# A change to a kernel

A Trainium2 kernel in raw Bass. Each change is traced through the code before it is run; then its result is given, and at the end why.

## The inputs

From the reference program:

~~~python
kernel_name = 'mk_macaron_d2_jaxref_r8_693ff9'
~~~

The reference program's inputs, by name, type and shape:

~~~text
L0_attn_hidden_states: float32 [4, 1024, 128]
L0_attn_in_proj_w: float32 [512, 128]
L0_attn_out_proj_w: float32 [128, 256]
L0_attn_conv_w_f: float32 [256, 4]
L0_attn_conv_b_f: float32 [256]
L0_attn_x_proj_w_f: float32 [40, 256]
L0_attn_dt_proj_w_f: float32 [256, 8]
L0_attn_dt_proj_b_f: float32 [256]
L0_attn_A_log_f: float32 [256, 16]
L0_attn_D_f: float32 [256]
L0_attn_conv_w_r: float32 [256, 4]
L0_attn_conv_b_r: float32 [256]
L0_attn_x_proj_w_r: float32 [40, 256]
L0_attn_dt_proj_w_r: float32 [256, 8]
L0_attn_dt_proj_b_r: float32 [256]
L0_attn_A_log_r: float32 [256, 16]
L0_attn_D_r: float32 [256]
L0_ffn_Wr1: float32 [128, 32]
L0_ffn_br1: float32 [32]
L0_ffn_Wr2: float32 [32, 8]
L0_ffn_br2: float32 [8]
L0_ffn_Ws1: float32 [128, 512]
L0_ffn_bs1: float32 [512]
L0_ffn_Ws2: float32 [512, 128]
L0_ffn_bs2: float32 [128]
L0_ffn_We1: float32 [8, 128, 512]
L0_ffn_be1: float32 [8, 512]
L0_ffn_We2: float32 [8, 512, 128]
L0_ffn_be2: float32 [8, 128]
L1_attn_w_in: float32 [384, 128]
L1_attn_b_in: float32 [384]
L1_attn_w_out: float32 [128, 128]
L1_attn_b_out: float32 [128]
L1_ffn_w1_w: float32 [512, 128]
L1_ffn_w1_s: float32 [512]
L1_ffn_w2_w: float32 [512, 128]
L1_ffn_w2_s: float32 [512]
L1_ffn_h1_w: float32 [512, 512]
L1_ffn_h1_s: float32 [512]
L1_ffn_h2_w: float32 [512, 512]
L1_ffn_h2_s: float32 [512]
L1_ffn_w3_w: float32 [128, 512]
L1_ffn_w3_s: float32 [128]
~~~

## The kernel

This version passes the check below. Parts that the changes do not touch are left out, as marked.

~~~python
from contextlib import ExitStack
import numpy as np
import concourse.bass as bass
from concourse import mybir
F32 = mybir.dt.float32
F32R = mybir.dt.float32r
ACT = mybir.ActivationFunctionType
ALU = mybir.AluOpType
AX = mybir.AxisListType.X
P = 128
NBATCH, SEQ = 4, 1024
TOKENS = NBATCH * SEQ
TILES = TOKENS // P
BLK = 512
NBLK = TOKENS // BLK
TPB = BLK // P
EPS = 1e-5
def wait(eng, sem, value):
    if not isinstance(value, int) or value > 0:
        eng.wait_ge(sem, value)
class Chain:
    def __init__(self, eng, sem, base=0):
        self.eng, self.sem, self.base, self.n = eng, sem, base, 0
    def step(self, ins):
        self.n += 1
        ins.then_inc(self.sem, 1)
        return ins
    def join(self):
        wait(self.eng, self.sem, self.base + self.n)
# ... lines 30 to 32 left out
    def sb(self, name, shape, dt=F32):
        return self.ctx.enter_context(self.nc.sbuf_tensor(f"{self.tag}_{name}", shape, dt))
    def ps(self, name, shape, dt=F32):
        return self.ctx.enter_context(self.nc.psum_tensor(f"{self.tag}_{name}", shape, dt))
    def sem(self, name):
        s = self.ctx.enter_context(self.nc.semaphore(f"{self.tag}_{name}"))
        self.sems.append(s)
        return s
# ... lines 41 to 49 left out
        last = dve.bn_stats(stats[:, t, :], x_tile(t))
# ... lines 51 to 54 left out
        last = dve.bn_aggr(mv[:, t, :], stats[:, t, :])
    return last
def moe_ffn(nc, tag, x, ident, w):
# ... lines 58 to 61 left out
    with ExitStack() as ctx:
        ph = Phase(nc, ctx, tag)
        sb, sem = ph.sb, ph.sem
# ... lines 65 to 83 left out
        xn = sb("xn", [P, TPB, P])
        xh, xl = sb("xh", [P, 2, BLK], F32R), sb("xl", [P, 2, BLK], F32R)
# ... lines 86 to 97 left out
        mx, sm, rs, top1, cm, top2, dd, tt, t1, wa, wb = map(g1, (
            "mx", "sm", "rs", "top1", "cm", "top2", "dd", "tt", "t1", "wa", "wb"))
# ... lines 100 to 109 left out
        s_pre = sem("pre")
# ... lines 111 to 113 left out
        s_xn = sem("xn")
        s_xT = sem("xT")
        s_xh, s_xl = sem("xh"), sem("xl")
        s_r1p, s_r1 = sem("r1p"), sem("r1")
        s_lg = sem("lg")
        s_gch = sem("gch")
# ... lines 120 to 130 left out
        s_aT, s_x = sem("aT"), sem("x")
        pieces = [(kind, j) for j in range(JOBS) for kind in (0, 1)]
        with nc.Block() as block:
# ... lines 134 to 294 left out
            def _(dve):
# ... lines 296 to 300 left out
                def normalize(b):
                    wait(dve, s_rstd, b + 1)
                    wait(dve, s_xT, b)
                    for t in range(TPB):
                        last = dve.tensor_scalar(xn[:, t, :], x[:, bass.ds((b * TPB + t) * P, P)],
                                                 mv[:, t, 0:1], rstd[:, t:t + 1], ALU.subtract, ALU.mult)
                    last.then_inc(s_xn, 1)
# ... lines 308 to 369 left out
                def update(b):
                    wait(dve, s_aT, b + 1)
                    xb = x[:, bass.ds(b * BLK, BLK)]
                    dve.scalar_tensor_tensor(xb, T[:], 0.5, xb, ALU.mult, ALU.add).then_inc(s_x, 1)
# ... lines 374 to 380 left out
                def total(b, par):
                    wait(dve, s_dn, JOBS * (b + 1))
                    wait(dve, s_acc, 7 * (b + 1))
                    dve.scalar_tensor_tensor(accf[:], Y[:, (par + E) % 2, :], bs2[:], acc[:],
                                             ALU.add, ALU.add).then_inc(s_yc, 1)
# ... lines 386 to 421 left out
                GATE = {(0, 0): (15,), (0, 1): (16,), (0, 2): (17,), (1, 0): (18, 19), (1, 1): (20, 21),
# ... lines 423 to 487 left out
def ternary_ffn(nc, tag, x, ident, w):
    KC = 4
# ... lines 490 to 492 left out
    with ExitStack() as ctx:
        ph = Phase(nc, ctx, tag)
        sb, sem = ph.sb, ph.sem
        NW = 2 + KC + KC + 1
        wh, wl = sb("wh", [P, NW, 512], F32R), sb("wl", [P, NW, 512], F32R)
# ... lines 498 to 503 left out
        xn = sb("xn", [P, TPB, P])
        xh, xl = sb("xh", [P, 2, BLK], F32R), sb("xl", [P, 2, BLK], F32R)
# ... lines 506 to 508 left out
        U = ph.ps("U", [P, 4, BLK])
        Y = ph.ps("Y", [P, 2, BLK])
        T = ph.ps("T", [P, BLK])
# ... lines 512 to 515 left out
        s_gch = sem("gch")
        s_mv, s_ve, s_rstd, s_xn = sem("mv"), sem("ve"), sem("rstd"), sem("xn")
        s_xT, s_xh, s_xl = sem("xT"), sem("xh"), sem("xl")
# ... lines 519 to 523 left out
        s_aT, s_x = sem("aT"), sem("x")
# ... lines 525 to 557 left out
                def passes(out, piece, c, a, rhs_h, rhs_l, start, stop):
                    c = slice(c * P, (c + 1) * P)
                    pe.matmul(out, wh[:, piece, c], rhs_h, start=start, stop=False)
                    pe.matmul(out, wl[:, piece, c], rhs_h, start=False, stop=False)
                    return pe.matmul(out, wh[:, piece, c], rhs_l, start=False, stop=stop)
# ... lines 563 to 722 left out
                def update(i, a):
                    wait(dve, s_aT, 2 * i + a + 1)
                    xb = x[:, bass.ds((2 * i + a) * BLK, BLK)]
                    dve.scalar_tensor_tensor(xb, T[:], 0.5, xb, ALU.mult, ALU.add).then_inc(s_x, 1)
# ... lines 727 to 770 left out
def mamba(nc, tag, x, ident, w):
    NS = 16
    DBC = 2 * 2 * NS
    DBL = DBC + 8
    HALF = 2
    NCH = SEQ // BLK
    TPS = SEQ // P
    PADW = 3
    PAIRS = 2 * NS * NCH
    UNITS = PAIRS * HALF
    PRE = 2 + 8
    with ExitStack() as ctx:
        ph = Phase(nc, ctx, tag)
        sb, sem = ph.sb, ph.sem
# ... lines 785 to 791 left out
        wo = sb("wo", [P, HALF, P])
# ... lines 793 to 797 left out
        xn = sb("xn", [P, TPS, P])
        xh, xl = sb("xh", [P, SEQ], F32R), sb("xl", [P, SEQ], F32R)
# ... lines 800 to 805 left out
        RING = 4
# ... lines 807 to 814 left out
        Y = ph.ps("Y", [P, 4, BLK])
        Bp = ph.ps("Bp", [P, 2, BLK])
        Cp = ph.ps("Cp", [P, BLK])
        O = ph.ps("O", [P, BLK])
        s_ld, s_sel = sem("ld"), sem("sel")
        s_cst, s_aexp, s_pre = sem("cst"), sem("aexp"), sem("pre")
        s_mv, s_ve, s_rstd = sem("mv"), sem("ve"), sem("rstd")
        s_gch = sem("gch")
        s_xn, s_pp = sem("xn"), sem("pp")
        s_xh, s_xl = sem("xh"), sem("xl")
# ... lines 825 to 833 left out
        s_o, s_x = sem("o"), sem("x")
# ... lines 835 to 844 left out
        def chunk(c):
            return slice(c * BLK, (c + 1) * BLK)
        with nc.Block() as block:
# ... lines 848 to 998 left out
            def _(dve):
                dve.wait_ge(s_cst, 3)
                ch = Chain(dve, s_gch)
                for t in range(TILES):
                    last = dve.bn_stats(stats[:, t, :], x[:, t * P:(t + 1) * P])
                ch.step(last)
                ch.join()
                for t in range(TILES):
                    last = dve.bn_aggr(mv[:, t, :], stats[:, t, :])
# ... lines 1008 to 1015 left out
                CONV, SPLIT, SOFT, GATE = 3, 1, 4, 2
                PER = 4 * CONV + 2 * SPLIT + 4 * SOFT + 4 * GATE
                def batch(i):
                    ch = Chain(dve, s_gch, 1 + PER * i)
                    for t in range(TPS):
                        last = dve.tensor_scalar(xn[:, t, :], x[:, bass.ds((i * TPS + t) * P, P)],
# ... lines 1022 to 1028 left out
                    for k in range(4):
# ... lines 1030 to 1032 left out
                        for s in range(4):
                            off = PADW - s if d == 0 else PADW + s
                            src = xpad[:, h, off:off + SEQ]
# ... lines 1036 to 1038 left out
                            else:
                                ins = dve.scalar_tensor_tensor(cv[:, k % 2, :], src, tap, cv[:, k % 2, :],
# ... lines 1041 to 1046 left out
                    for d in range(2):
# ... lines 1048 to 1050 left out
                        dve.tensor_tensor(bcs[32:64, d, :], dbl[32:64, d, :],
                                          bcs[32:64, d, :].bitcast(F32), ALU.subtract).then_inc(s_bcs, 1)
# ... lines 1053 to 1068 left out
                    for g in range(UNITS):
                        d, n, c, h = units[g]
                        G, Q = i * UNITS + g, i * PAIRS + g // 2
                        wait(dve, s_B, Q + 1)
                        dve.tensor_tensor(bx[:, g % RING, :], u[:, d, h, chunk(c)], Bp[:, (g // 2) % 2, :],
                                          ALU.mult).then_inc(s_bx, 1)
# ... lines 1075 to 1091 left out
                    for c in range(NCH):
                        wait(dve, s_o, NCH * i + c + 1)
                        xb = x[:, bass.ds(i * SEQ + c * BLK, BLK)]
                        dve.tensor_tensor(xb, xb, O[:], ALU.add).then_inc(s_x, 1)
                def scan(i, g):
                    d, n, c, h = units[g]
                    G = i * UNITS + g
                    wait(dve, s_dA, G + 1)
                    wait(dve, s_bx, G + 1)
                    wait(dve, s_hc, G - RING + 1)
# ... lines 1102 to 1104 left out
                    else:
                        wait(dve, s_scan, G - 1)
                        prev = (g - 2) % RING
                        init = H[:, prev, BLK - 1:BLK] if d == 0 else H[:, prev, 0:1]
                    if d == 0:
                        dve.tensor_tensor_scan(H[:, s, :], dA[:, s, :], bx[:, s, :], init, ALU.mult, ALU.add)\
                           .then_inc(s_scan, 1)
                    else:
                        dve.tensor_tensor_scan(H[:, s, ::-1], dA[:, s, ::-1], bx[:, s, ::-1], init,
                                               ALU.mult, ALU.add).then_inc(s_scan, 1)
                batch(0)
                with dve.Fori(1, NBATCH) as i:
                    batch(i)
            @block.gpsimd
            def _(pool):
# ... lines 1120 to 1124 left out
                pool.tensor_scalar(veps[:], mv[:, :, 1], EPS, None, ALU.add).then_inc(s_ve, 1)
                pool.wait_ge(s_ve, 1)
                pool.tensor_tensor(rstd[:], veps[:], mhalf[:], ALU.pow).then_inc(s_rstd, 1)
                def batch(i):
                    for g in range(UNITS):
                        G, Q = i * UNITS + g, i * PAIRS + g // 2
                        wait(pool, s_scan, G + 1)
                        wait(pool, s_cb, Q + 1)
                        wait(pool, s_y, G - RING + 1)
                        pool.tensor_tensor(hc[:, g % RING, :], H[:, g % RING, :], cb[:, (g // 2) % RING, :],
                                           ALU.mult).then_inc(s_hc, 1)
                batch(0)
                with pool.Fori(1, NBATCH) as i:
                    batch(i)
        ph.clear()
def attention(nc, tag, x, ident, w):
    GROUPS, GH = 4, 4
    HD = 8
# ... lines 1143 to 1166 stand in the diff
        NW = 2 * GROUPS
        wst = sb("wst", [P, NW, P])
        wh, wl = sb("wh", [P, NW, P], F32R), sb("wl", [P, NW, P], F32R)
        wvs = sb("wvs", [P, GROUPS * GH * VW])
        wvh, wvl = sb("wvh", [P, GROUPS * GH * VW], F32R), sb("wvl", [P, GROUPS * GH * VW], F32R)
        vb = sb("vb", [P, GROUPS * GH * VW])
        bias, scale, low = sb("bias", [P, NW]), sb("scale", [P, NW]), sb("low", [P, NW])
        bsc = sb("bsc", [P, NW])
# ... lines 1175 to 1180 stand in the diff
        veps, rstd = sb("veps", [P, TILES]), sb("rstd", [P, TILES])
# ... lines 1182 to 1188 stand in the diff
        pt = sb("pt", [P, PR, BLK])
        ov = sb("ov", [P, NCH, BLK])
        rs = sb("rs", [P, TPB, GH])
        on = sb("on", [P, TPS, P])
        oT = sb("oT", [P, NCH, BLK])
        att, pos = sb("att", [P, BLK]), sb("pos", [P, BLK])
        W = ph.ps("W", [P, 5, BLK])
        PV = ph.ps("PV", [P, NCH, BLK])
        M = ph.ps("M", [P, BLK])
# ... lines 1198 to 1214 stand in the diff
        def chunk(c):
            return slice(c * BLK, (c + 1) * BLK)
        def tile(t):
# ... lines 1218 to 1225 stand in the diff
                for dst, src in LOADS:
                    sp.dma_start(dst, src).then_inc(s_ld, 16)
            @block.tensor
            def _(pe):
                def passes(out, ah, al, bh, bl):
# ... lines 1231 to 1346 stand in the diff
                    for j in range(GH):
                        u = v * GH + j
                        n = (i * GROUPS + g) * NT * GH + u
                        wait(act, s_T, n + 1)
# ... lines 1351 to 1387 stand in the diff
                ch = Chain(dve, s_gch)
                for t in range(TILES):
                    last = dve.bn_stats(stats[:, t, :], x[:, tile(t)])
                ch.step(last)
                ch.join()
                for t in range(TILES):
                    last = dve.bn_aggr(mv[:, t, :], stats[:, t, :])
                last.then_inc(s_mv, 1)
                dve.tensor_tensor(bsc[:], bias[:], scale[:], ALU.mult)
                dve.tensor_copy(idr[:], ident[:])
                dve.tensor_copy(mneg[:], mask[:]).then_inc(s_pre, 1)
# ... lines 1399 to 1493 stand in the diff
                pool.memset(V[:], 0.0).then_inc(s_cst, 1)
                pool.memset(mt[:], 0.0).then_inc(s_cst, 1)
                pool.memset(zero[:], 0.0).then_inc(s_cst, 1)
                pool.wait_ge(s_cst, 4)
                pool.wait_ge(s_mv, 1)
# ... lines 1499 to 1515 stand in the diff
                def mask_step(i, g, v):
                    wait(pool, s_exp, ((i * GROUPS + g) * NT + v + 1) * GH)
                    pool.tensor_tensor(spare[:, DIAG.index(v) % 4:DIAG.index(v) % 4 + 1], zero[:, 0, 0:1], zero[:, 0, 0:1],
                                       ALU.add)
# ... lines 1520 to 1536 stand in the diff
    with ExitStack() as ctx:
        x = ctx.enter_context(nc.sbuf_tensor("x", [P, (TILES + PAD) * P], F32))
        ident = ctx.enter_context(nc.sbuf_tensor("ident", [P, P], F32))
        s_load = ctx.enter_context(nc.semaphore("load"))
        s_store = ctx.enter_context(nc.semaphore("store"))
        x_tiles = x[:, 0:TOKENS].rearrange("p (t c) -> p t c", t=TILES)
        with nc.Block() as block:
            @block.sync
            def _(sp):
                sp.dma_start(x_tiles, hidden.rearrange("b (t p) c -> p (b t) c", p=P)).then_inc(s_load, 16)
                sp.dma_start(ident[:], identity).then_inc(s_load, 16)
                sp.wait_ge(s_load, 32)
            @block.gpsimd
            def _(pool):
                pool.memset(x[:, TOKENS:], 0.0)
        moe_ffn(nc, "m0", x, ident, moe)
        mamba(nc, "a0", x, ident, mam)
        moe_ffn(nc, "m1", x, ident, moe)
        ternary_ffn(nc, "t0", x, ident, tern)
        attention(nc, "a1", x, ident, att)
        ternary_ffn(nc, "t1", x, ident, tern)
        with nc.Block() as block:
            @block.sync
            def _(sp):
# ... lines 1561 to 1564 left out
def moe_layout(inp):
    g = lambda n: inp["L0_ffn_" + n]
    E, H, HID = g("be2").shape[0], g("Wr1").shape[1], g("Ws1").shape[1]
# ... lines 1568 to 1619 left out
def attention_layout(inp):
    g = lambda n: inp["L1_attn_" + n]
    w_in, b_in = g("w_in"), g("b_in")
    HEADS, HD, GH, ROWS = 16, 8, 4, 32
    GROUPS = HEADS // GH
    wqk = np.zeros((P, 2, GROUPS, GH, ROWS), np.float32)
    bqk, low = np.zeros((2, GROUPS, GH, ROWS), np.float32), np.zeros((2, GROUPS, GH, ROWS), np.float32)
    scale = np.ones((2, GROUPS, GH, ROWS), np.float32)
    for kind in range(2):
# ... lines 1629 to 1636 left out
    scale[0] = np.float32(1.0 / np.sqrt(HD))
# ... lines 1638 to 1640 left out
    cols = lambda a: a.reshape(2 * GROUPS, P).T
# ... lines 1642 to 1655 left out
        return nc.dram_tensor(name, a.shape, mybir.dt.from_np(a.dtype), kind="ExternalInput").ap()
# ... lines 1657 to 1664 left out
~~~

## The check

Each version is built for the chip and then run in the instruction-level simulator with its race detector on. The run must end, and the outputs must be finite and agree with the reference within bounds. A version can fail by a data race, a semaphore race, a deadlock, NaN or inf, wrong values, a read of memory that it has not written, or a refusal by the build. The simulator fills memory that was never written with NaN and refuses most reads of bytes that still belong to an earlier tile.

## Change 1, to the kernel above

~~~diff
--- before.py
+++ after.py
@@ -1143,24 +1143,78 @@
     ROWS = P // GH
     NCH, TPS = SEQ // BLK, SEQ // P
     VW = HD + 1
-    NPP = NCH + 2 * GROUPS * NCH + TPS // 2
+    GV = GH * VW
     PR = 2 * GH
     SU = [(t, c, j) for t in range(TPS) for c in range(t // TPB + 1) for j in range(GH)]
     STEPS = [(c, kt) for c in range(NCH) for kt in range(TPB * (c + 1))]
     NS, NT = len(SU), len(STEPS)
     SPS = NS // NT
     DIAG = [v for v, (c, kt) in enumerate(STEPS) if kt >= TPB * c]
-    def m_uses(g):
+    def slot_uses(stage, g):
+        if stage == "tail":
+            return {3: ("norm", -1, 3, 1), 4: ("oT", -1, 0, 0), 5: ("oT", -1, 0, 1),
+                    6: ("O", -1, 0, 0), 7: ("O", -1, 0, 1)}
         uses = {}
-        if 0 <= g < GROUPS:
-            uses[1], uses[9] = ("max", g, 1), ("norm", g, 0)
-        if 0 <= g - 1 < GROUPS:
-            uses[3] = ("norm", g - 1, 1)
-        if g + 1 < GROUPS:
-            uses[7] = ("max", g + 1, 0)
+        if stage == "pre":
+            uses.update({-7: ("xT", 0, 0, 0), -6: ("xT", 0, 0, 1), -5: ("Q", 0, 0, 0), -4: ("Q", 0, 0, 1),
+                         -3: ("K", 0, 0, 0), -2: ("K", 0, 0, 1), -1: ("V", 0, 0, 0)})
+        else:
+            uses[1], uses[9] = ("max", 0, g, 1), ("norm", 0, g, 0)
+            if g:
+                uses[3] = ("norm", 0, g - 1, 1)
+            elif stage != "first":
+                uses[3] = ("norm", -1, 3, 1)
+        if stage != "last" or g + 2 < GROUPS:
+            rel, n = (g + 2) // GROUPS, (g + 2) % GROUPS
+            uses.update({0: ("Q", rel, n, 0), 2: ("Q", rel, n, 1), 4: ("K", rel, n, 0), 5: ("K", rel, n, 1),
+                         6: ("V", rel, n, 0)})
+        if stage != "last" or g + 1 < GROUPS:
+            uses[7] = ("max", (g + 1) // GROUPS, (g + 1) % GROUPS, 0)
+        if stage in ("mid", "last"):
+            if g == 0:
+                uses[8], uses[10], uses[11] = ("oT", -1, 0, 0), ("oT", -1, 0, 1), ("O", -1, 0, 0)
+            if g == 1:
+                uses[8] = ("O", -1, 0, 1)
+        if stage in ("first", "mid") and g == 1:
+            uses[10], uses[11] = ("xT", 1, 0, 0), ("xT", 1, 0, 1)
         return uses
-    M_ORDER = [u for g in range(-1, GROUPS + 1) for _, u in sorted(m_uses(g).items())]
-    NM = len(M_ORDER)
+    SLOTS = {"pre": [-1], "first": [0, 1, 2, 3], "mid": [0, 1, 2, 3], "last": [0, 1, 2, 3], "tail": [0]}
+    LIST = {st: [(g, v, u) for g in gs for v, u in sorted(slot_uses(st, g).items())]
+            for st, gs in SLOTS.items()}
+    WEIGHT = {"M": lambda k: 1, "D": lambda k: k not in ("Q", "K", "oT"), "A": lambda k: k in ("Q", "K", "oT"),
+              "C": lambda k: {"norm": 1, "O": 3}.get(k, 0)}
+    def total(w, stage, keep=lambda g, v: True):
+        return sum(int(WEIGHT[w](u[0])) for g, v, u in LIST[stage] if keep(g, v))
+    def base(w, stage, i):
+        if stage == "pre":
+            return 0
+        n = total(w, "pre")
+        if stage == "first":
+            return n
+        n += total(w, "first") + (i - 1) * total(w, "mid")
+        return n if stage != "tail" else n - total(w, "mid") + total(w, "last")
+    def through(w, stage, i, g, v):
+        if g >= SLOTS[stage][0]:
+            return base(w, stage, i) + total(w, stage, lambda gg, vv: (gg, vv) <= (g, v))
+        prev = {"first": "pre", "mid": "mid", "last": "mid", "tail": "last"}[stage]
+        last = SLOTS[prev][-1]
+        return base(w, stage, i) - total(w, prev, lambda gg, vv: gg == last and vv > v)
+    def steps(stage):
+        return range(-7, NT) if stage == "pre" else range(8) if stage == "tail" else range(NT)
+    def has_exp(stage):
+        return stage not in ("pre", "tail")
+    def has_max(stage, g):
+        return stage != "tail" and not (stage == "last" and g + 1 == GROUPS)
+    def all_slots(slot, eng):
+        slot("pre", 0, -1)
+        for g in range(GROUPS):
+            slot("first", 0, g)
+        with eng.Fori(1, NBATCH - 1) as i:
+            for g in range(GROUPS):
+                slot("mid", i, g)
+        for g in range(GROUPS):
+            slot("last", NBATCH - 1, g)
+        slot("tail", NBATCH, 0)
     with ExitStack() as ctx:
         ph = Phase(nc, ctx, tag)
         sb, sem = ph.sb, ph.sem
@@ -1175,6 +1229,7 @@
         wo, bo = sb("wo", [P, P]), sb("bo", [P, P])
         mask = sb("mask", [P, P])
         idr, mneg = sb("idr", [P, P], F32R), sb("mneg", [P, P], F32R)
+        stk = sb("stk", [P, 2, BLK])
         mhalf, zero = sb("mhalf", [P, TILES]), sb("zero", [P, TPB, GH])
         spare = sb("spare", [P, 4])
         stats, mv = sb("stats", [P, TILES, 6]), sb("mv", [P, TILES, 2])
@@ -1182,7 +1237,7 @@
         xn = sb("xn", [P, TPS, P])
         xh, xl = sb("xh", [P, SEQ], F32R), sb("xl", [P, SEQ], F32R)
         qf, qh = sb("qf", [P, 2, BLK]), sb("qh", [P, 2, BLK], F32R)
-        QK = sb("QK", [P, 2, GROUPS, SEQ], F32R)
+        Q, K = sb("Q", [P, GROUPS * GH, SEQ], F32R), sb("K", [P, GROUPS, SEQ], F32R)
         V = sb("V", [P, TPS, GROUPS * GH, ROWS])
         mx, mx0, mxh = sb("mx", [P, 2, TPS, GH]), sb("mx0", [P, 2, GH]), sb("mxh", [P, 2, TPB, GH], F32R)
         mt = sb("mt", [P, NCH, TPB, P])
@@ -1198,17 +1253,13 @@
         s_ld, s_cst, s_wh, s_pre = sem("ld"), sem("cst"), sem("wh"), sem("pre")
         s_mv, s_ve, s_rstd = sem("mv"), sem("ve"), sem("rstd")
         s_gch, s_pch = sem("gch"), sem("pch")
-        s_xn, s_pp = sem("xn"), sem("pp")
-        s_xh, s_xl = sem("xh"), sem("xl")
-        s_qf, s_qh, s_st = sem("qf"), sem("qh"), sem("st")
-        s_v = sem("v")
+        s_xn, s_xh = sem("xn"), sem("xh")
+        s_M, s_Md, s_Ma = sem("M"), sem("Md"), sem("Ma")
+        s_st, s_q = sem("st"), sem("q")
         s_S, s_max = sem("S"), sem("max")
         s_mx, s_sp = sem("mx"), sem("sp")
-        s_M, s_Mr = sem("M"), sem("Mr")
         s_T, s_exp, s_pm = sem("T"), sem("exp"), sem("pm")
         s_pv, s_ov = sem("pv"), sem("ov")
-        s_onT, s_oT = sem("onT"), sem("oTs")
-        s_o, s_x = sem("o"), sem("x")
         LOADS = ((wst[:], w["w_qk"]), (wvs[:], w["w_v"]), (vb[:], w["b_v"]), (bias[:], w["b_qk"]),
                  (scale[:], w["scale"]), (low[:], w["low"]), (wo[:], w["w_out"]), (bo[:], w["b_out"]),
                  (mask[:], w["mask"]))
@@ -1218,8 +1269,6 @@
             return slice(t * P, (t + 1) * P)
         def head(j):
             return slice(ROWS * j, ROWS * (j + 1))
-        def m_index(i, use):
-            return NM * i + M_ORDER.index(use)
         with nc.Block() as block:
             @block.sync
             def _(sp):
@@ -1231,116 +1280,100 @@
                     pe.matmul(out, ah, bh, start=True, stop=False)
                     pe.matmul(out, al, bh, start=False, stop=False)
                     return pe.matmul(out, ah, bl, start=False, stop=True)
-                def prologue(i):
-                    wait(pe, s_xn, i + 1)
-                    for c in range(NCH):
-                        for t in range(TPB):
-                            mm = pe.transpose(W[:, c, tile(t)], xn[:, TPB * c + t, :], ident[:])
-                        mm.then_inc(s_pp, 1)
-                    wait(pe, s_xl, 2 * i + 2)
-                    n = NCH
-                    for k in range(NW):
-                        for c in range(NCH):
-                            if n >= 6:
-                                wait(pe, s_qf, 16 * i + n - 5)
-                            passes(W[:, n % 4, :], wh[:, k, :], wl[:, k, :], xh[:, chunk(c)], xl[:, chunk(c)])\
-                                .then_inc(s_pp, 1)
-                            n += 1
-                    for k in range(TPS // 2):
-                        wait(pe, s_qf, 16 * i + n - 5)
-                        for a in range(2):
-                            t = tile(2 * k + a)
-                            mm = passes(W[:, n % 4, a * GROUPS * GH * VW:(a + 1) * GROUPS * GH * VW],
-                                        xh[:, t], xl[:, t], wvh[:], wvl[:])
-                        mm.then_inc(s_pp, 1)
-                        n += 1
-                def max_unit(i, g, s):
+                def max_unit(G, g, s):
                     t, c, j = SU[s]
-                    n = (i * GROUPS + g) * NS + s
+                    n = G * NS + s
                     cols = min(BLK, (t + 1) * P - c * BLK)
                     diag = c == t // TPB
                     wait(pe, s_max, n - 1)
                     out = W[:, s % 2, 0:cols]
-                    mm = pe.matmul(out, QK[head(j), 0, g, tile(t)], QK[head(j), 1, g, c * BLK:c * BLK + cols],
+                    mm = pe.matmul(out, Q[:, g * GH + j, tile(t)], K[:, g, c * BLK:c * BLK + cols],
                                    start=True, stop=not diag)
                     if diag:
                         mm = pe.matmul(W[:, s % 2, cols - P:cols], idr[:], mneg[:], start=False, stop=True)
                     mm.then_inc(s_S, 1)
-                def exp_step(i, g, v):
+                def exp_unit(stage, i, g, v, j):
+                    c, kt = STEPS[v]
+                    r = max(0, kt - TPB * c)
+                    if kt == 0 and j == 0:
+                        wait(pe, s_Md, through("D", stage, i, g, 1) if c else through("D", stage, i, g - 1, 7))
+                    u = v * GH + j
+                    n = (i * GROUPS + g) * NT * GH + u
+                    wait(pe, s_exp, n - 2)
+                    pe.matmul(W[:, 2 + u % 3, 0:BLK - r * P], K[:, g, tile(kt)],
+                              Q[:, g * GH + j, c * BLK + r * P:(c + 1) * BLK],
+                              start=True, stop=True).then_inc(s_T, 1)
+                def value_step(G, g, v):
                     c, kt = STEPS[v]
                     r = max(0, kt - TPB * c)
                     if kt == 0:
-                        wait(pe, s_Mr, m_index(i, ("max", g, c)) + 1)
+                        wait(pe, s_ov, 2 * (G - 1) + c + 1)
                     for j in range(GH):
                         u = v * GH + j
-                        n = (i * GROUPS + g) * NT * GH + u
-                        wait(pe, s_exp, n - 2)
-                        pe.matmul(W[:, 2 + u % 3, 0:BLK - r * P], QK[head(j), 1, g, tile(kt)],
-                                  QK[head(j), 0, g, c * BLK + r * P:(c + 1) * BLK],
-                                  start=True, stop=True).then_inc(s_T, 1)
-                def value_step(i, g, v):
-                    c, kt = STEPS[v]
-                    r = max(0, kt - TPB * c)
-                    if kt == 0:
-                        wait(pe, s_ov, 8 * i + 2 * (g - 1) + c + 1)
-                    for j in range(GH):
-                        u = v * GH + j
-                        n = (i * GROUPS + g) * NT * GH + u
+                        n = G * NT * GH + u
                         if v in DIAG:
-                            wait(pe, s_pm, (i * GROUPS + g) * len(DIAG) + DIAG.index(v) + 1)
+                            wait(pe, s_pm, G * len(DIAG) + DIAG.index(v) + 1)
                         else:
                             wait(pe, s_exp, n + 1)
                         pe.matmul(PV[head(j), c, r * P:], V[:, kt, g * GH + j, :], pt[:, u % PR, 0:BLK - r * P],
                                   start=kt == 0, stop=kt == TPB * (c + 1) - 1).then_inc(s_pv, 1)
-                def m_use(i, use):
-                    kind, g, c = use
-                    if kind == "max":
-                        wait(pe, s_sp, 8 * i + 2 * g + c + 1)
+                def m_use(stage, i, g, v, use):
+                    kind, rel, n, c = use
+                    G = (i + rel) * GROUPS + n
+                    wait(pe, s_Md, through("D", stage, i, g, v - 1))
+                    wait(pe, s_Ma, through("A", stage, i, g, v - 1))
+                    if kind in ("max", "norm", "xT", "oT"):
+                        if kind == "max":
+                            wait(pe, s_sp, 2 * G + c + 1)
+                            src = [mt[:, c, t, :] for t in range(TPB)]
+                        elif kind == "norm":
+                            wait(pe, s_ov, 2 * G + c + 1)
+                            src = [ov[:, c, tile(t)] for t in range(TPB)]
+                        elif kind == "xT":
+                            wait(pe, s_xn, i + rel + 1)
+                            src = [xn[:, TPB * c + t, :] for t in range(TPB)]
+                        else:
+                            src = [on[:, TPB * c + t, :] for t in range(TPB)]
+                        for t in range(TPB):
+                            mm = pe.transpose(M[:, tile(t)], src[t], ident[:])
+                    elif kind in ("Q", "K"):
+                        k = n if kind == "Q" else GROUPS + n
+                        mm = passes(M[:], wh[:, k, :], wl[:, k, :], xh[:, chunk(c)], xl[:, chunk(c)])
+                    elif kind == "V":
+                        f = slice(n * GV, (n + 1) * GV)
+                        for t in range(TPS):
+                            mm = passes(M[:, t * GV:(t + 1) * GV], xh[:, tile(t)], xl[:, tile(t)],
+                                        wvh[:, f], wvl[:, f])
                     else:
-                        wait(pe, s_ov, 8 * i + 2 * g + c + 1)
-                    wait(pe, s_Mr, m_index(i, use))
-                    for t in range(TPB):
-                        src = mt[:, c, t, :] if kind == "max" else ov[:, c, tile(t)]
-                        mm = pe.transpose(M[:, tile(t)], src, ident[:])
+                        for t in range(TPB):
+                            mm = pe.matmul(M[:, tile(t)], oT[:, c, tile(t)], wo[:], start=True, stop=True)
                     mm.then_inc(s_M, 1)
-                def batch(i):
-                    prologue(i)
-                    wait(pe, s_st, 16 * (i + 1))
-                    wait(pe, s_v, (TPS // 2) * (i + 1))
-                    for g in range(-1, GROUPS + 1):
-                        uses = m_uses(g)
-                        for v in range(NT):
-                            if 0 <= g < GROUPS:
-                                exp_step(i, g, v)
-                            if g + 1 < GROUPS:
-                                for s in range(SPS * v, SPS * (v + 1)):
-                                    max_unit(i, g + 1, s)
-                            if v in uses:
-                                m_use(i, uses[v])
-                            if 0 < v and 0 <= g < GROUPS:
-                                value_step(i, g, v - 1)
-                            if v == 0 and 0 <= g - 1:
-                                value_step(i, g - 1, NT - 1)
-                    wait(pe, s_Mr, NM * (i + 1))
-                    for c in range(NCH):
-                        for t in range(TPB):
-                            mm = pe.transpose(W[:, 2 + c, tile(t)], on[:, TPB * c + t, :], ident[:])
-                        mm.then_inc(s_onT, 1)
-                    for c in range(NCH):
-                        wait(pe, s_oT, 2 * i + c + 1)
-                        for t in range(TPB):
-                            mm = pe.matmul(W[:, c, tile(t)], oT[:, c, tile(t)], wo[:], start=True, stop=True)
-                        mm.then_inc(s_o, 1)
+                def slot(stage, i, g):
+                    G = i * GROUPS + g
+                    uses = slot_uses(stage, g)
+                    for v in steps(stage):
+                        for j in range(GH):
+                            if has_exp(stage):
+                                exp_unit(stage, i, g, v, j)
+                            if has_max(stage, g) and v >= 0:
+                                if v == 0 and j == 0:
+                                    wait(pe, s_q, 2 * G + 4)
+                                    wait(pe, s_st, 4 * G + 8)
+                                max_unit(G + 1, (g + 1) % GROUPS, SPS * v + j)
+                        if v in uses:
+                            m_use(stage, i, g, v, uses[v])
+                        if v > 0 and has_exp(stage):
+                            value_step(G, g, v - 1)
+                        if v == 0 and stage != "pre" and (stage, g) != ("first", 0):
+                            value_step(G - 1, (g - 1) % GROUPS, NT - 1)
                 pe.wait_ge(s_pre, 3)
-                batch(0)
-                with pe.Fori(1, NBATCH) as i:
-                    batch(i)
+                all_slots(slot, pe)
             @block.scalar
             def _(act):
                 act.wait_ge(s_ld, 16 * len(LOADS))
                 act.activation(wh[:], wst[:], ACT.Copy).then_inc(s_wh, 1)
                 act.activation(wvh[:], wvs[:], ACT.Copy).then_inc(s_wh, 1)
-                act.wait_ge(s_pre, 3)
+                act.wait_ge(s_pre, 4)
                 def exp_step(i, g, v):
                     c, kt = STEPS[v]
                     r = max(0, kt - TPB * c)
@@ -1351,37 +1384,50 @@
                         wait(act, s_pv, n - PR + 1)
                         act.activation(pt[:, u % PR, 0:BLK - r * P], W[:, 2 + u % 3, 0:BLK - r * P],
                                        ACT.Exp).then_inc(s_exp, 1)
-                def take_out(i, g, c):
-                    wait(act, s_pv, ((i * GROUPS + g) * NT + (TPB if c == 0 else NT)) * GH)
-                    if g:
-                        wait(act, s_M, m_index(i, ("norm", g - 1, c)) + 1)
+                def take_out(stage, i, g, c):
+                    G = i * GROUPS + g - c
+                    wait(act, s_pv, (G * NT + (TPB if c == 0 else NT)) * GH)
+                    if not (isinstance(G, int) and G == 0):
+                        wait(act, s_M, through("M", stage, i, g - 1, 9 if c == 0 else 3))
                     act.activation(ov[:, c, :], PV[:, c, :], ACT.Copy).then_inc(s_ov, 1)
-                def batch(i):
-                    for c in range(NCH):
-                        wait(act, s_pp, NPP * i + c + 1)
-                        act.activation(xh[:, chunk(c)], W[:, c, :], ACT.Copy).then_inc(s_xh, 1)
-                    for k in range(NW):
-                        for c in range(NCH):
-                            m = 2 * k + c
-                            n = NCH + m
-                            wait(act, s_pp, NPP * i + n + 1)
-                            wait(act, s_st, 16 * i + m - 1)
-                            act.activation(qf[:, m % 2, :], W[:, n % 4, :], ACT.Identity,
-                                           bias=bsc[:, k:k + 1], scale=scale[:, k:k + 1]).then_inc(s_qf, 1)
-                    for g in range(GROUPS + 1):
-                        for v in range(NT):
-                            if g < GROUPS:
-                                exp_step(i, g, v)
-                            if v == 5 and g < GROUPS:
-                                take_out(i, g, 0)
-                            if v == 1 and g:
-                                take_out(i, g - 1, 1)
-                    for c in range(NCH):
-                        wait(act, s_onT, 2 * i + c + 1)
-                        act.activation(oT[:, c, :], W[:, 2 + c, :], ACT.Copy).then_inc(s_oT, 1)
-                batch(0)
-                with act.Fori(1, NBATCH) as i:
-                    batch(i)
+                def m_read(stage, i, g, v, use):
+                    kind, rel, n, c = use
+                    if kind not in ("Q", "K", "oT", "xT"):
+                        return
+                    wait(act, s_M, through("M", stage, i, g, v))
+                    if kind == "xT":
+                        act.activation(xh[:, chunk(c)], M[:], ACT.Copy).then_inc(s_xh, 1)
+                    elif kind == "oT":
+                        act.activation(oT[:, c, :], M[:], ACT.Copy).then_inc(s_Ma, 1)
+                    else:
+                        G = (i + rel) * GROUPS + n
+                        m, k = (c, n) if kind == "Q" else (2 + c, GROUPS + n)
+                        wait(act, s_st, 4 * G + m - 1)
+                        act.activation(qf[:, m % 2, :], M[:], ACT.Identity,
+                                       bias=bsc[:, k:k + 1], scale=scale[:, k:k + 1])
+                        act.activation(qh[:, m % 2, :], M[:], ACT.Identity,
+                                       bias=bsc[:, k:k + 1], scale=scale[:, k:k + 1]).then_inc(s_Ma, 1)
+                def queries(i, use):
+                    kind, rel, n, c = use
+                    G = (i + rel) * GROUPS + n
+                    wait(act, s_st, 4 * G + c + 1)
+                    for j in range(GH):
+                        last = act.activation(Q[head(j), n * GH + j, chunk(c)], stk[head(j), c, :], ACT.Copy)
+                    last.then_inc(s_q, 1)
+                def slot(stage, i, g):
+                    uses = slot_uses(stage, g)
+                    for v in steps(stage):
+                        if has_exp(stage):
+                            exp_step(i, g, v)
+                        if v == 5 and has_exp(stage):
+                            take_out(stage, i, g, 0)
+                        if v == 1 and stage != "pre" and (stage, g) != ("first", 0):
+                            take_out(stage, i, g, 1)
+                        if v in uses:
+                            m_read(stage, i, g, v, uses[v])
+                        if v - 2 in uses and uses[v - 2][0] == "Q":
+                            queries(i, uses[v - 2])
+                all_slots(slot, act)
             @block.vector
             def _(dve):
                 dve.wait_ge(s_ld, 16 * len(LOADS))
@@ -1399,95 +1445,102 @@
                 dve.wait_ge(s_wh, 2)
                 dve.tensor_tensor(wl[:], wst[:], wh[:].bitcast(F32), ALU.subtract).then_inc(s_pre, 1)
                 dve.tensor_tensor(wvl[:], wvs[:], wvh[:].bitcast(F32), ALU.subtract).then_inc(s_pre, 1)
+                dve.memset(Q[:].bitcast(F32), 0.0).then_inc(s_pre, 1)
                 dve.wait_ge(s_cst, 4)
                 dve.wait_ge(s_rstd, 1)
-                PER = 8 * 1 + NCH * 3
-                def max_unit(i, g, s):
+                def max_unit(G, g, s):
                     t, c, j = SU[s]
-                    n = (i * GROUPS + g) * NS + s
+                    n = G * NS + s
                     wait(dve, s_S, n + 1)
                     if s == 0:
-                        wait(dve, s_sp, 8 * i + 2 * (g - 1))
+                        wait(dve, s_sp, 2 * (G - 1))
                     last = c == t // TPB
                     dst = mx[:, g % 2, t, j:j + 1] if last else mx0[:, t % 2, j:j + 1]
                     dve.tensor_reduce(dst, W[:, s % 2, 0:min(BLK, (t + 1) * P - c * BLK)], AX, ALU.max)\
                        .then_inc(s_max, 1)
-                def both_chunks(i, g, t):
+                def both_chunks(G, g, t):
                     n = max(s for s in range(NS) if SU[s][0] == t)
-                    wait(dve, s_max, (i * GROUPS + g) * NS + n + 1)
+                    wait(dve, s_max, G * NS + n + 1)
                     dve.tensor_tensor(mx[:, g % 2, t, :], mx[:, g % 2, t, :], mx0[:, t % 2, :], ALU.max)\
                        .then_inc(s_mx, 1)
-                def m_use(i, use, ch):
-                    kind, g, c = use
-                    wait(dve, s_M, m_index(i, use) + 1)
+                def m_read(stage, i, g, v, use, ch):
+                    kind, rel, n, c = use
+                    if kind in ("Q", "K", "oT"):
+                        return
+                    wait(dve, s_M, through("M", stage, i, g, v))
+                    if kind == "xT":
+                        wait(dve, s_xh, 2 * (i + rel) + c + 1)
+                        dve.tensor_tensor(xl[:, chunk(c)], M[:], xh[:, chunk(c)].bitcast(F32), ALU.subtract)\
+                           .then_inc(s_Md, 1)
+                        return
                     if kind == "max":
-                        q = QK[:, 0, g, chunk(c)]
-                        dve.tensor_tensor(q, q.bitcast(F32), M[:], ALU.add).then_inc(s_Mr, 1)
-                    else:
+                        for j in range(GH):
+                            q = Q[head(j), n * GH + j, chunk(c)]
+                            last = dve.tensor_tensor(q, q.bitcast(F32), M[head(j), :], ALU.add)
+                    elif kind == "norm":
                         m4 = M[:].rearrange("p (t j r) -> p t j r", t=TPB, j=GH)
                         ch.step(dve.reciprocal(rs[:], m4[:, :, :, HD]))
                         ch.join()
-                        out = on[:, TPB * c:TPB * (c + 1), g * GH * HD:(g + 1) * GH * HD]
-                        dve.tensor_tensor(out.rearrange("p t (j d) -> p t j d", j=GH), m4[:, :, :, 0:HD],
-                                          rs[:].unsqueeze(3).broadcast_to((P, TPB, GH, HD)), ALU.mult)\
-                           .then_inc(s_Mr, 1)
-                def batch(i):
-                    ch = Chain(dve, s_gch, 1 + PER * i)
+                        out = on[:, TPB * c:TPB * (c + 1), n * GH * HD:(n + 1) * GH * HD]
+                        last = dve.tensor_tensor(out.rearrange("p t (j d) -> p t j d", j=GH), m4[:, :, :, 0:HD],
+                                                 rs[:].unsqueeze(3).broadcast_to((P, TPB, GH, HD)), ALU.mult)
+                    elif kind == "V":
+                        last = dve.tensor_tensor(V[:, :, n * GH:(n + 1) * GH, 0:VW],
+                                                 M[:, 0:TPS * GV].rearrange("p (t h e) -> p t h e", t=TPS, e=VW),
+                                                 vb[:, n * GV:(n + 1) * GV].rearrange("p (h e) -> p h e", e=VW)
+                                                 .unsqueeze(1).broadcast_to((P, TPS, GH, VW)), ALU.add)
+                    else:
+                        xb = x[:, bass.ds((i + rel) * SEQ + c * BLK, BLK)]
+                        ch.step(dve.tensor_tensor(att[:].rearrange("p (t f) -> p t f", t=TPB),
+                                                  M[:].rearrange("p (t f) -> p t f", t=TPB),
+                                                  bo[:].unsqueeze(1).broadcast_to((P, TPB, P)), ALU.add))
+                        ch.join()
+                        ch.step(dve.scalar_tensor_tensor(pos[:], att[:], 0.0, xb, ALU.max, ALU.add))
+                        ch.join()
+                        last = dve.scalar_tensor_tensor(xb, att[:], 0.0, pos[:], ALU.min, ALU.add)
+                    last.then_inc(s_Md, 1)
+                def stack(stage, i, g, v, use):
+                    kind, rel, n, c = use
+                    G = (i + rel) * GROUPS + n
+                    m, k = (c, n) if kind == "Q" else (2 + c, GROUPS + n)
+                    wait(dve, s_Ma, through("A", stage, i, g, v))
+                    if kind == "Q":
+                        wait(dve, s_q, 2 * (G - 1) + c + 1)
+                        out = stk[:, c, :]
+                    else:
+                        out = K[:, n, chunk(c)]
+                    dve.scalar_tensor_tensor(out, qh[:, m % 2, :].bitcast(F32), low[:, k:k + 1],
+                                             qf[:, m % 2, :], ALU.mult, ALU.add).then_inc(s_st, 1)
+                def normalize(i):
                     for t in range(TPS):
                         last = dve.tensor_scalar(xn[:, t, :], x[:, bass.ds((i * TPS + t) * P, P)],
                                                  mv[:, bass.ds(i * TPS + t, 1), 0:1].rearrange("p a b -> p (a b)"),
                                                  rstd[:, bass.ds(i * TPS + t, 1)], ALU.subtract, ALU.mult)
                     last.then_inc(s_xn, 1)
-                    for c in range(NCH):
-                        wait(dve, s_xh, 2 * i + c + 1)
-                        dve.tensor_tensor(xl[:, chunk(c)], W[:, c, :], xh[:, chunk(c)].bitcast(F32),
-                                          ALU.subtract).then_inc(s_xl, 1)
-                    for m in range(2 * NW + 1):
-                        if m < 2 * NW:
-                            wait(dve, s_qf, 16 * i + m + 1)
-                            dve.tensor_copy(qh[:, m % 2, :], qf[:, m % 2, :]).then_inc(s_qh, 1)
-                        if m:
-                            k, c, s = (m - 1) // 2, (m - 1) % 2, (m - 1) % 2
-                            wait(dve, s_qh, 16 * i + m)
-                            dve.scalar_tensor_tensor(QK[:, k // GROUPS, k % GROUPS, chunk(c)],
-                                                     qh[:, s, :].bitcast(F32), low[:, k:k + 1], qf[:, s, :],
-                                                     ALU.mult, ALU.add).then_inc(s_st, 1)
-                    for k in range(TPS // 2):
-                        n = NCH + 2 * NW + k
-                        wait(dve, s_pp, NPP * i + n + 1)
-                        for a in range(2):
-                            src = W[:, n % 4, a * GROUPS * GH * VW:(a + 1) * GROUPS * GH * VW]
-                            last = dve.tensor_tensor(V[:, 2 * k + a, :, 0:VW],
-                                                     src.rearrange("p (h e) -> p h e", e=VW),
-                                                     vb[:].rearrange("p (h e) -> p h e", e=VW), ALU.add)
-                        last.then_inc(s_v, 1)
-                    for g in range(-1, GROUPS + 1):
-                        uses = m_uses(g)
-                        for v in range(NT):
-                            if v - 1 in uses:
-                                m_use(i, uses[v - 1], ch)
-                            if g + 1 < GROUPS:
-                                for s in range(SPS * v, SPS * (v + 1)):
-                                    max_unit(i, g + 1, s)
-                                    t = SU[s][0]
-                                    if t > TPB and SU[s - 1][0] == t - 1:
-                                        both_chunks(i, g + 1, t - 1)
-                        if g + 1 < GROUPS:
-                            both_chunks(i, g + 1, TPS - 1)
-                    for c in range(NCH):
-                        wait(dve, s_o, 2 * i + c + 1)
-                        ch.step(dve.tensor_tensor(att[:].rearrange("p (t f) -> p t f", t=TPB),
-                                                  W[:, c, :].rearrange("p (t f) -> p t f", t=TPB),
-                                                  bo[:].unsqueeze(1).broadcast_to((P, TPB, P)), ALU.add))
-                        ch.join()
-                        xb = x[:, bass.ds(i * SEQ + c * BLK, BLK)]
-                        ch.step(dve.scalar_tensor_tensor(pos[:], att[:], 0.0, xb, ALU.max, ALU.add))
-                        ch.join()
-                        ch.step(dve.scalar_tensor_tensor(xb, att[:], 0.0, pos[:], ALU.min, ALU.add))
-                        ch.join()
-                batch(0)
-                with dve.Fori(1, NBATCH) as i:
-                    batch(i)
+                def slot(stage, i, g):
+                    G = i * GROUPS + g
+                    uses = slot_uses(stage, g)
+                    if g == SLOTS[stage][0]:
+                        chain[0] = Chain(dve, s_gch, 1 + base("C", stage, i))
+                    if stage == "pre":
+                        normalize(0)
+                    for v in steps(stage):
+                        if has_max(stage, g) and v >= 0:
+                            for s in range(SPS * v, SPS * (v + 1)):
+                                max_unit(G + 1, (g + 1) % GROUPS, s)
+                                t = SU[s][0]
+                                if t > TPB and SU[s - 1][0] == t - 1:
+                                    both_chunks(G + 1, (g + 1) % GROUPS, t - 1)
+                        if v - 1 in uses and uses[v - 1][0] in ("Q", "K"):
+                            stack(stage, i, g, v - 1, uses[v - 1])
+                        if v in uses:
+                            m_read(stage, i, g, v, uses[v], chain[0])
+                        if v == 8 and g == 1 and stage in ("first", "mid"):
+                            normalize(i + 1)
+                    if has_max(stage, g):
+                        both_chunks(G + 1, (g + 1) % GROUPS, TPS - 1)
+                chain = [None]
+                all_slots(slot, dve)
             @block.gpsimd
             def _(pool):
                 pool.memset(mhalf[:], -0.5).then_inc(s_cst, 1)
@@ -1499,17 +1552,17 @@
                 pool.tensor_scalar(veps[:], mv[:, :, 1], EPS, None, ALU.add).then_inc(s_ve, 1)
                 pool.wait_ge(s_ve, 1)
                 pool.tensor_tensor(rstd[:], veps[:], mhalf[:], ALU.pow).then_inc(s_rstd, 1)
-                def split_max(i, g, c):
+                def split_max(stage, i, slot, G, g, c):
                     if c == 0:
-                        wait(pool, s_max, (i * GROUPS + g) * NS + TPB * GH)
+                        wait(pool, s_max, G * NS + TPB * GH)
                     else:
-                        wait(pool, s_mx, (i * GROUPS + g + 1) * TPB)
-                    if g:
-                        wait(pool, s_M, m_index(i, ("max", g - 1, c)) + 1)
+                        wait(pool, s_mx, (G + 1) * TPB)
+                    if not (isinstance(G, int) and G == 0):
+                        wait(pool, s_M, through("M", stage, i, slot - 1, 1 if c else 7))
                     src = mx[:, g % 2, TPB * c:TPB * (c + 1), :]
                     m4 = mt[:, c, :, :].rearrange("p t (j r) -> p t j r", j=GH)
                     pool.tensor_tensor(mxh[:, c, :, :], src, zero[:], ALU.add).then_inc(s_pch, 1)
-                    wait(pool, s_pch, 8 * i + 2 * g + c + 1)
+                    wait(pool, s_pch, 2 * G + c + 1)
                     high = mxh[:, c, :, :].bitcast(F32)
                     pool.tensor_tensor(m4[:, :, :, 3 * HD], zero[:], high, ALU.subtract)
                     pool.tensor_tensor(m4[:, :, :, 3 * HD + 1], high, src, ALU.subtract).then_inc(s_sp, 1)
@@ -1520,17 +1573,18 @@
                     d = pt[:, (v % 2) * GH:(v % 2 + 1) * GH, 0:P]
                     pool.affine_select(out=d, in_=d, compare_op=ALU.is_ge, fill=0.0, base=0,
                                        pattern=[[0, GH], [1, P]], channel_multiplier=-1).then_inc(s_pm, 1)
-                def batch(i):
-                    split_max(i, 0, 0)
-                    for g in range(GROUPS):
-                        split_max(i, g, 1)
-                        for v in DIAG:
-                            if v == DIAG[TPB] and g + 1 < GROUPS:
-                                split_max(i, g + 1, 0)
+                def slot(stage, i, g):
+                    G = i * GROUPS + g
+                    if has_exp(stage):
+                        split_max(stage, i, g, G, g, 1)
+                        for v in DIAG[:TPB]:
                             mask_step(i, g, v)
-                batch(0)
-                with pool.Fori(1, NBATCH) as i:
-                    batch(i)
+                    if has_max(stage, g):
+                        split_max(stage, i, g, G + 1, (g + 1) % GROUPS, 0)
+                    if has_exp(stage):
+                        for v in DIAG[TPB:]:
+                            mask_step(i, g, v)
+                all_slots(slot, pool)
         ph.clear()
 def macaron_program(nc, hidden, identity, out, moe, mam, tern, att):
     PAD = 2 * TPB
~~~

### Trace

1. Hunks in order.
- Helpers: `m_uses`/`M_ORDER` are replaced by `slot_uses`, `LIST`, `WEIGHT`, `total`, `base`, `through`, `all_slots`, which peel the batches into pre, first, mid (loop), last and tail.
- Buffers: `stk` is new; `QK` becomes `Q` [P,16,1024] and `K` [P,4,1024].
- Semaphores: most of the prologue set is dropped; `s_Md`, `s_Ma`, `s_q` are new.
- PE: the prologue goes; xT, Q, K, V, oT and O now use the single PSUM bank `M`; scores contract over all partitions of `Q`.
- ACT: `m_read`, `queries`, `take_out` with `through` counts.
- DVE: `Q` memset, `m_read`, `stack`, `normalize`, a chain per stage.
- Pool: `split_max` is regrouped.

2. Space. Per partition: `Q` 65536, `K` 16384, `V` 16384, `pt` 16384, `x` about 20480, `wst/wh/wl` 12288, `xh/xl` 8192, `qf/qh` 8192, and seven 4096-byte items (`stk`, `xn`, `mt`, `ov`, `on`, `oT`, `att` with `pos`). The small ones bring the sum to about 200 KB. The Trainium skill's SBUF page gives about 208 KiB usable (212992 bytes), so some 12 KiB remain. PSUM is 5 + 2 + 1 = 8 banks, as before.

3. Constants. `SU` has (4 + 8)·4 = 48 entries, `STEPS` 12, `SPS` is 4 and `DIAG` is [0,1,2,3,8,9,10,11]. In mid g=0 the keys 0 to 11 each occur once; in mid g=1 as well. No use is overwritten in the dictionary.

4. Is bank `M` reused too early? `m_use` waits `through("D", ..., v - 1)` and `through("A", ..., v - 1)`. For xT both engines read `M`, but DVE first waits `s_xh`, so the two reads are ordered, and `s_Md` comes after both. For Q and K, ACT reads twice and the second read carries `s_Ma`; the Trainium skill describes ScalarE's queue as strict FIFO. In pre: xT gives Md 1 and 2, then Q0, Q0, K0, K0 give Ma 1 to 4, V0 gives Md 3. The counts follow `WEIGHT`. Nothing is loose here.

5. Are `Q` and `K` complete before the scores? `stack` gives four `s_st` per group and `queries` two `s_q`. PE at pre (G = -1) waits `2 * G + 4` = 2 and `4 * G + 8` = 4, which is all of group 0. The rows of `Q` outside each head come from `dve.memset(Q[:].bitcast(F32), 0.0)`, the fourth `s_pre`, and ACT waits for 4 before writing. In `stack`, `wait(dve, s_q, 2 * (G - 1) + c + 1)` guards reuse of `stk`. These close.

6. Does overwriting `Q` for a later batch meet a live read? Slot 2 writes group 0 of the next batch; group 0's exponent matmuls ended in slot 0, earlier in PE order than the M matmul that the writer waits for. `V` group 0 is last read in slot 1 at v=0, before V at slot 2 v=6. `xh` is rewritten at slot 1 v=10, after its last use at v=6.

7. Does the max path hang? At slot g v=1, PE waits `s_sp` 2G+2; Pool issues that split first in the slot, after `s_mx` 4(G+1), which DVE reaches at the end of slot g-1. At v=7 PE needs 2(G+1)+1; Pool needs masks 0 to 3 and 16 reductions, both ready after v=3. The stage crossings use `through`: for mid g=0 with v=7 one norm is subtracted, and slot 3 of first holds the same uses as slot 3 of mid. No cycle.

8. `on` and `oT`: oT chunk 0 at slot 0 v=8 comes before norm at v=9 rewrites group 0 of `on`; chunk 1 at v=10 comes before slot 1 v=3. O at v=11 waits Ma through v=10. Order holds.

9. The DVE chain on `s_gch`: does the base agree with the increments? The stage base is `Chain(dve, s_gch, 1 + base("C", stage, i))`, with weights `"C": lambda k: {"norm": 1, "O": 3}.get(k, 0)`. The norm branch has one `ch.step` (the reciprocal). The O branch has `ch.step(dve.tensor_tensor(att...` and `ch.step(dve.scalar_tensor_tensor(pos[:]...`; the third instruction is `last = dve.scalar_tensor_tensor(xb, att[:], 0.0, pos[:], ALU.min, ALU.add)` and only gets `last.then_inc(s_Md, 1)`. So O adds 2, not 3. The removed code had a third `ch.step` and matched `NCH * 3`.

10. Running the numbers. The opening statistics step makes `s_gch` 1. Pre has no norm. First has one norm in slot 0 and two in each of slots 1 to 3: 7, so the count is 8. Mid i=1 has base 1 + 0 + 7 = 8, which agrees; its first norm waits for 9 and gets it. During mid i=1 there are 8 norms and 2 O uses: the actual sum is 8 + 4 = 12, so the count ends at 20. `total("C", "mid")` is 8 + 6 = 14.

11. Mid i=2: base = 1 + 7 + 14 = 22. The first chain use is the norm at slot 0 v=3. Its reciprocal raises `s_gch` to 21, then `ch.join()` waits for 22 + 1 = 23. Does another instruction raise it? Every `Chain` on `s_gch` in this phase belongs to DVE, and DVE itself is stopped at this wait. Nothing supplies the missing two. PE next stops at slot 0 v=4, where `m_use` needs the Md count of that norm, and ACT and Pool follow.

12. Could something fail earlier? Up to mid i=1 all counts checked agree, and V's 4-D view of `M` (8·36 = 288 columns, three free dims) is of the same rank as the norm's. In V each region's three passes finish before the next `start=True` clears bits in the bank, so no partial sum is lost.

13. Weighing. The stop at the reciprocal's join in the third batch holds on every schedule, since it is arithmetic on one engine's own semaphore. No race or wrong read was found ahead of it. The forecast is a deadlock: DVE waiting for `s_gch` 23 while it stands at 21.

Verdict before the run: it deadlocks (chance of passing: 3 in 100).

### Result

The version deadlocked.

~~~text
DeadlockException: Deadlock detected!
simulate(): machine quiescent with 10 timeline(s) still parked — deadlock:
  Core 0: DVE waits for an instruction of its own.
  The program has branches, so an instruction said to be still to come may never run.
  Core 0: DVE is stuck at I-28097 (TensorTensor, kernel.py:1485): a1_gch (Sem245) is 21 and must be >= 23. DVE I-28091 (Reciprocal, kernel.py:1482) adds 1 on each pass of its loop, and DVE is stuck in that loop at I-28097; 28 more instructions would add to it.
  Core 0: SP is stuck at I-30374 (EventSemaphore, just after kernel.py:1276): barrier_Pool_Activation_PE_DVE_SP_release (Sem97) is 0 and must be >= 1. PL I-30377 (EventSemaphore, just before kernel.py:46) would add 4, but comes 216 instructions after I-29935, where PL is stuck; 4 more instructions would add to it.
  Core 0: PE is stuck at I-20661 (Matmult, kernel.py:1290): a1_max (Sem255) is 448 and must be >= 449. DVE I-27998 (TensorReduce, kernel.py:1459) adds 1 on each pass of its loop, and DVE is stuck in that loop at I-28097; 335 more instructions would add to it.
  Core 0: PL is stuck at I-2993
~~~

## Trying a fix

Steps 9 to 11 found this fault: DVE's TensorTensor wait, `a1_gch` 21 against 23, is the norm join after the first pass of mid. `WEIGHT["C"]` must give "O" the 2 chain steps its branch makes; the third instruction already signals `s_Md`, and no join needs it.

~~~diff
--- before.py
+++ after.py
@@ -1183,5 +1183,5 @@
             for st, gs in SLOTS.items()}
     WEIGHT = {"M": lambda k: 1, "D": lambda k: k not in ("Q", "K", "oT"), "A": lambda k: k in ("Q", "K", "oT"),
-              "C": lambda k: {"norm": 1, "O": 3}.get(k, 0)}
+              "C": lambda k: {"norm": 1, "O": 2}.get(k, 0)}
     def total(w, stage, keep=lambda g, v: True):
         return sum(int(WEIGHT[w](u[0])) for g, v, u in LIST[stage] if keep(g, v))
~~~

The mid total becomes 8 + 4 = 12, so the bases are 8, 20, 32 for `last` and 44 for `tail`, whose joins reach 45, 46, 47, 48 and 49. Reuse of `att` and `pos` stays ordered by `s_Md` through PE's next `M` use. No space or other count changes. The remaining risk is a fault in the stages not yet run, `last` and `tail`, or in the values; the printed counts there agree. Chance of passing: 86 in 100.

The patched version passed the check.

The run confirms that the stages `last` and `tail` also finish, with outputs within bounds and no race reported; the patched version was not run on a chip. The patch cures the fault: the bases now follow the steps really made, and no wait or overlap is given up. The other place is the O branch, where a third step on `s_gch` would have to stand beside the `s_Md` increment; that was not tried.

## Why change 1 failed

A wait for at least a count needs increments that add up to it, and an engine stopped at a wait cannot supply its own that come after that wait. The rule comes from the code and the message. Before the change, three `ch.step` calls per chunk matched `NCH * 3`, so the base held on every trip. A chip would also hang, because the same instructions supply the increments (not run).

The trace in hindsight. The forecast was right, and steps 9 to 11 decided it.

Step 11 has one false detail: "PE next stops at slot 0 v=4, where `m_use` needs the Md count". PE stands in `max_unit`, at `wait(pe, s_max, n - 1)`, needing `a1_max` 449 with 448 present. So n = 450 = 9·48 + 18, which is v=4, j=2, ahead of that `m_use`. The value v=4 was right.

The passing run of the patched version settles, for the build and the simulator, that the buffers of step 2 fit and that the max path of step 7 does not hang.

To carry over. When a change replaces a fixed per-batch semaphore base with a table of weights, count the increments each branch really makes against its weight. Then run the base into the second trip of the loop, since in this case the first trip agreed.
